# A change to a kernel

A Trainium2 kernel in Tile for eight cores. Each change is traced through the code before it is run; then its result is given, and at the end why.

## The inputs

The reference program's inputs, by name, type and shape, before any split over the cores:

~~~text
L0_attn_a_x: bfloat16 [8, 512, 256]
L0_attn_a_W_q: bfloat16 [256, 256]
L0_attn_a_W_k: bfloat16 [256, 256]
L0_attn_a_W_v: bfloat16 [256, 256]
L0_attn_b_q_w: bfloat16 [16, 64, 256]
L0_attn_b_q_b: bfloat16 [16, 1, 64]
L0_attn_b_k_w: bfloat16 [16, 64, 256]
L0_attn_b_k_b: bfloat16 [16, 1, 64]
L0_attn_b_v_w: bfloat16 [16, 64, 256]
L0_attn_b_v_b: bfloat16 [16, 1, 64]
L0_attn_b_l_w: bfloat16 [256, 1024]
L0_attn_b_l_b: bfloat16 [1, 256]
L0_ffn_W_r: bfloat16 [256, 256]
L0_ffn_W_k: bfloat16 [256, 256]
L0_ffn_W_v: bfloat16 [256, 256]
L0_ffn_mu_r: bfloat16 [256]
L0_ffn_mu_k: bfloat16 [256]
~~~

## The kernel

This version passes the check below.

~~~python
from contextlib import ExitStack
from concourse import bass, mybir
from concourse.masks import make_identity
from concourse.replica_groups import get_dma_mask_from_physical, logical_to_physical_core_id
BF = mybir.dt.bfloat16
F32 = mybir.dt.float32
AF = mybir.ActivationFunctionType
OP = mybir.AluOpType
AX = mybir.AxisListType
ET = mybir.EngineType
CORES = ("core_a", "core_b", "hbm")
L_MAX = 1e20
def input_shard_spec():
    return {"L0_attn_a_x": (CORES, None, None)}
def kernel(tc, ins, outs):
    nc = tc.nc
    out = outs[0]
    x_in = ins["L0_attn_a_x"]
    with tc.sbuf_pool(name="const", bufs=1) as cst, tc.sbuf_pool(name="rot", bufs=3) as rot, \
            tc.psum_pool(name="ps", bufs=1) as ps, tc.sbuf_pool(name="attn", bufs=2) as at, \
            tc.manual_schedule(engines={ET.PE, ET.Activation, ET.DVE, ET.Pool}):
        def bank(shape, dtype, name):
            return ps.tile(shape, dtype, name=name, tag="s", bufs=5)
        def bank2(shape, dtype, name):
            return ps.tile(shape, dtype, name=name, tag="pp", bufs=2)
        pid = nc.sync.partition_id()
        x_sb = cst.tile([128, 4, 256], BF, name="x_sb")
        xr = x_in[0].rearrange("(t p) d -> p t d", p=128)
        nc.sync.dma_start(out=x_sb[:, 0:2, :], in_=xr[:, 0:2, :])
        nc.scalar.dma_start(out=x_sb[:, 2:4, :], in_=xr[:, 2:4, :])
        nat = {}
        def load_nat(key, eng):
            t = cst.tile([128, 2, 256], BF, name="nat_" + key)
            eng.dma_start(out=t[:], in_=ins["L0_attn_a_W_" + key].rearrange("(c p) d -> p c d", p=128))
            nat[key] = t
        load_nat("k", nc.sync)
        load_nat("v", nc.scalar)
        load_nat("q", nc.sync)
        small = cst.tile([20, 128], BF, name="small")
        nc.sync.dma_start(out=small[16:18, :], in_=ins["L0_ffn_mu_r"].rearrange("(c p) -> c p", p=128))
        nc.sync.dma_start(out=small[18:20, :], in_=ins["L0_ffn_mu_k"].rearrange("(c p) -> c p", p=128))
        nc.sync.dma_start(out=small[0:8, :], in_=ins["L0_attn_b_q_b"].rearrange("(c h) o p -> c (h o p)", h=2))
        nc.sync.dma_start(out=small[8:16, :], in_=ins["L0_attn_b_k_b"].rearrange("(c h) o p -> c (h o p)", h=2))
        raw = {}
        for key in ("k", "r", "v"):
            raw[key] = cst.tile([128, 2, 256], BF, name="raw_" + key)
            for dc in range(2):
                nc.sync.dma_start(out=raw[key][:, dc, :], in_=ins["L0_ffn_W_" + key][:, dc * 128 : dc * 128 + 128], transpose=True)
        WB = {k: cst.tile([128, 2, 1024], BF, name="wb_" + k) for k in ("q", "k", "v")}
        for w in ("q", "k", "v"):
            for dc in range(2):
                src = ins["L0_attn_b_%s_w" % w].rearrange("h p d -> (h p) d")
                nc.sync.dma_start(out=WB[w][:, dc, :], in_=src[:, dc * 128 : dc * 128 + 128], transpose=True)
        vb_bc = cst.tile([128, 1024], BF, name="vb_bc")
        lb_bc = cst.tile([128, 256], BF, name="lb_bc")
        nc.sync.dma_start(out=lb_bc[:], in_=ins["L0_attn_b_l_b"].rearrange("o n -> (o n)").partition_broadcast(128))
        nc.sync.dma_start(out=vb_bc[:], in_=ins["L0_attn_b_v_b"].rearrange("h o p -> (o h p)").partition_broadcast(128))
        LWT = cst.tile([128, 9, 256], BF, name="lwt")
        for c in range(8):
            nc.sync.dma_start(out=LWT[:, c + 1, :], in_=ins["L0_attn_b_l_w"][:, c * 128 : c * 128 + 128], transpose=True)
        warm = cst.tile([128, 1], F32, name="warm")
        nhalf = cst.tile([128, 8], F32, name="nhalf")
        nc.vector.memset(nhalf[:], -0.5)
        nc.scalar.activation(out=warm[:], in_=nhalf[:, 0:1], func=AF.Exp)
        zeros = cst.tile([128, 512], BF, name="zeros")
        nc.vector.memset(zeros[:], 0.0)
        ident = cst.tile([128, 128], BF, name="ident")
        make_identity(nc, ident[:])
        accs = [ps.tile([128, 2, 256], F32, name="acc0")]
        idle = bank([128, 512], F32, "idle")
        def acc(t):
            return accs[t // 2][:, t % 2, :]
        def keep_warm(n):
            for _ in range(n):
                nc.tensor.matmul(idle[:], lhsT=zeros[:, 0:128], rhs=zeros[:], start=True, stop=True, skip_group_check=True)
        keep_warm(6)
        ones_c = cst.tile([128, 128], BF, name="ones_c")
        nc.gpsimd.memset(ones_c[:], 1.0 / 512.0)
        every = cst.tile([128, 8, 4, 256], BF, name="every")
        x4 = cst.tile([128, 4, 256], BF, name="x4")
        WT = {k: cst.tile([128, 2, 256], BF, name="wt_" + k) for k in ("q", "k", "v", "fk", "fr", "fv", "fk2", "fr2")}
        smallT = cst.tile([128, 20], F32, name="smallT")
        omu = cst.tile([128, 4], F32, name="omu")
        xT2 = cst.tile([128, 2, 513], BF, name="xT2")
        xT4 = cst.tile([128, 2, 513], BF, name="xT4")
        nc.gpsimd.memset(xT2[:, :, 0:1], 0.0)
        nc.gpsimd.memset(xT4[:, :, 0:1], 0.0)
        class LN:
            def __init__(self, src, xT, off, t0, n, tag):
                self.src, self.xT, self.off, self.t0, self.n, self.tag = src, xT, off, t0, n, "%s%d" % (tag, t0)
                self.st = cst.tile([128, n, 6], F32, name="st" + self.tag)
                self.mv = cst.tile([128, n, 2], F32, name="mv" + self.tag)
                self.rs = cst.tile([128, n], F32, name="rs" + self.tag)
                self.ve = cst.tile([128, n], F32, name="ve" + self.tag)
                self.xn = cst.tile([128, n, 256], BF, name="xn" + self.tag)
                self.pt = {}
            def bn(self, src=None):
                for i in range(self.n):
                    a = src(self.t0 + i) if src else self.src[:, self.t0 + i, :]
                    nc.vector.bn_stats(out=self.st[:, i, :], in_=a)
            def pow(self):
                for i in range(self.n):
                    self.agg(i)
                self.rsqrt()
            def agg(self, i):
                nc.vector.bn_aggr(out=self.mv[:, i, :], in_=self.st[:, i, :])
            def rsqrt(self):
                nc.vector.tensor_scalar(out=self.ve[:], in0=self.mv[:, :, 1], scalar1=1e-5, scalar2=None, op0=OP.add)
                nc.gpsimd.tensor_tensor(out=self.rs[:], in0=self.ve[:], in1=nhalf[:, 0 : self.n], op=OP.pow)
            def norm(self, i=None, src=None):
                for i in range(self.n) if i is None else [i]:
                    nc.vector.tensor_scalar(
                        out=self.xn[:, i, :], in0=src(self.t0 + i) if src else self.src[:, self.t0 + i, :], scalar1=self.mv[:, i, 0:1], scalar2=self.rs[:, i : i + 1],
                        op0=OP.subtract, op1=OP.mult,
                    )
            def tr(self, i, eng):
                pt = bank([128, 2, 128], BF, "pt" + self.tag)
                for dc in range(2):
                    nc.tensor.transpose(pt[:, dc, :], self.xn[:, i, dc * 128 : dc * 128 + 128], ident[:])
                c = self.off + (self.t0 + i) * 128
                if eng == "v":
                    nc.vector.tensor_copy(out=self.xT[:, :, c : c + 128], in_=pt[:])
                else:
                    nc.scalar.copy(out=self.xT[:, :, c : c + 128], in_=pt[:])
        xT1 = cst.tile([128, 2, 512], BF, name="xT1")
        a0, a1 = LN(x_sb, xT1, 0, 0, 2, "1"), LN(x_sb, xT1, 0, 2, 2, "1")
        ve1 = cst.tile([128, 4], F32, name="ve1")
        def center(a):
            a.bn()
            a.agg(0)
            a.agg(1)
            for i in range(2):
                nc.vector.tensor_scalar(out=a.xn[:, i, :], in0=x_sb[:, a.t0 + i, :], scalar1=a.mv[:, i, 0:1], scalar2=None, op0=OP.subtract)
        center(a0)
        center(a1)
        for a in (a0, a1):
            nc.vector.tensor_scalar(out=ve1[:, a.t0 : a.t0 + 2], in0=a.mv[:, :, 1], scalar1=1e-5, scalar2=None, op0=OP.add)
        ptw = {}
        def wtr(key, pool):
            ptw[key] = pool([128, 2, 256], BF, "ptw")
            for ec in range(2):
                for dc in range(2):
                    nc.tensor.transpose(ptw[key][:, dc, ec * 128 : ec * 128 + 128], nat[key][:, ec, dc * 128 : dc * 128 + 128], ident[:])
        wtr("k", bank)
        nc.scalar.copy(out=WT["k"][:], in_=ptw["k"][:])
        a0.tr(0, "s")
        wtr("v", bank2)
        a0.tr(1, "s")
        wtr("q", bank2)
        nc.scalar.copy(out=WT["v"][:], in_=ptw["v"][:])
        ss = cst.tile([128, 2, 4], F32, name="ss")
        ssc = cst.tile([128, 2, 4], F32, name="ssc")
        rn = cst.tile([128, 2, 4], F32, name="rn")
        kv = cst.tile([128, 4, 256], BF, name="kv")
        pg = acc(0)
        PR, PQ = {}, {}
        def a_mm(key, ps=(0, 1)):
            for p in ps:
                two = (bank2 if key == "q" else bank)([128, 2, 256], F32, "p" + key)
                PR[key, p] = two
                for i in range(2):
                    t = 2 * p + i
                    for dc in range(2):
                        nc.tensor.matmul(two[:, i, :], lhsT=xT1[:, dc, t * 128 : t * 128 + 128], rhs=WT[key][:, dc, :], start=dc == 0 and i == 0, stop=dc == 1, skip_group_check=True)
                    PQ[key, t] = two[:, i, :]
        vsb = cst.tile([128, 4, 256], BF, name="vsb")
        def a_sq(j, t):
            junk = rot.tile([128, 256], BF, name="junk")
            nc.scalar.activation(out=junk[:], in_=PQ["kq"[j], t], func=AF.Square, accum_out=ss[:, j, t : t + 1])
        def a_pow(j, t):
            v, sc = ve1[:, t : t + 2], ssc[:, j, t : t + 2]
            nc.vector.scalar_tensor_tensor(out=sc, in0=v, scalar=1e-24, in1=ss[:, j, t : t + 2], op0=OP.mult, op1=OP.max)
            if j == 0:
                nc.vector.tensor_tensor(out=sc, in0=sc, in1=v, op=OP.mult)
            nc.gpsimd.tensor_tensor(out=rn[:, j, t : t + 2], in0=ssc[:, j, t : t + 2], in1=nhalf[:, 0:2], op=OP.pow)
        def a_kv(t):
            nc.vector.scalar_tensor_tensor(out=kv[:, t, :], in0=PQ["k", t], scalar=rn[:, 0, t : t + 1], in1=vsb[:, t, :], op0=OP.mult, op1=OP.mult)
            nc.tensor.matmul(pg, lhsT=ones_c[:], rhs=kv[:, t, :], start=t == 0, stop=t == 3)
        def fscale(key, dc, eng=None):
            mu = 2 if key[0] == "k" else 0
            sc = omu[:, mu + dc : mu + dc + 1] if len(key) == 2 else smallT[:, 16 + mu + dc : 17 + mu + dc]
            if eng is None:
                nc.scalar.activation(out=WT["f" + key][:, dc, :], in_=raw[key[0]][:, dc, :], func=AF.Copy, scale=sc)
            else:
                eng.tensor_scalar(out=WT["f" + key][:, dc, :], in0=raw[key[0]][:, dc, :], scalar1=sc, scalar2=None, op0=OP.mult)
        a_mm("k", (0,))
        a_sq(0, 0)
        a_sq(0, 1)
        a1.tr(0, "v")
        a1.tr(1, "v")
        nc.vector.tensor_copy(out=WT["q"][:], in_=ptw["q"][:])
        a_pow(0, 0)
        a_mm("k", (1,))
        a_sq(0, 2)
        a_sq(0, 3)
        a_mm("v")
        nc.vector.tensor_copy(out=vsb[:, 0:2, :], in_=PR["v", 0][:])
        nc.scalar.copy(out=vsb[:, 2:4, :], in_=PR["v", 1][:])
        a_pow(0, 2)
        a_mm("q")
        for t in range(4):
            a_sq(1, t)
        keep_warm(3)
        a_kv(0)
        a_kv(1)
        a_pow(1, 0)
        a_kv(2)
        a_kv(3)
        a_pow(1, 2)
        QS = {}
        for t in range(2):
            QS[t] = rot.tile([128, 256], BF, name="qs", bufs=2)
            nc.vector.tensor_scalar(out=QS[t][:], in0=PQ["q", t], scalar1=rn[:, 1, t : t + 1], scalar2=None, op0=OP.mult)
        pts = bank([128, 20], BF, "pts")
        nc.tensor.transpose(pts[:], small[:], ident[0:20, 0:20])
        gf = cst.tile([128, 256], BF, name="gf")
        nc.scalar.copy(out=gf[:], in_=pg)
        qs2 = cst.tile([128, 256], BF, name="qs2")
        nc.scalar.activation(out=qs2[:], in_=PQ["q", 2], func=AF.Copy, scale=rn[:, 1, 2:3])
        nc.scalar.copy(out=smallT[:], in_=pts[:])
        keep_warm(11)
        x1 = cst.tile([128, 4, 256], BF, name="x1")
        b0, b1 = LN(x1, xT2, 1, 0, 2, "2"), LN(x1, xT2, 1, 2, 2, "2")
        QG = {}
        def x1_mul(t):
            QG[t] = rot.tile([128, 256], BF, name="qg", bufs=4)
            if t in QS:
                nc.vector.tensor_tensor(out=QG[t][:], in0=QS[t][:], in1=gf[:], op=OP.mult)
                return
            nc.vector.scalar_tensor_tensor(out=QG[t][:], in0=PQ["q", t], scalar=rn[:, 1, t : t + 1], in1=gf[:], op0=OP.mult, op1=OP.mult)
        def x1_add(t, eng):
            eng.tensor_tensor(out=x1[:, t, :], in0=QG[t][:], in1=x_sb[:, t, :], op=OP.add)
        x1_mul(0)
        x1_mul(1)
        QG[2] = rot.tile([128, 256], BF, name="qg", bufs=4)
        nc.gpsimd.tensor_tensor(out=QG[2][:], in0=qs2[:], in1=gf[:], op=OP.mult)
        nc.gpsimd.tensor_scalar(out=omu[:], in0=smallT[:, 16:20], scalar1=-1.0, scalar2=1.0, op0=OP.mult, op1=OP.add)
        x1_add(2, nc.gpsimd)
        x1_add(0, nc.vector)
        x1_add(1, nc.vector)
        for key in ("k", "k2", "r"):
            for dc in range(2):
                fscale(key, dc)
        b0.bn()
        b0.pow()
        x1_mul(3)
        nc.vector.bn_stats(out=b1.st[:, 0, :], in_=x1[:, 2, :])
        x1_add(3, nc.vector)
        b0.norm()
        nc.vector.bn_stats(out=b1.st[:, 1, :], in_=x1[:, 3, :])
        fscale("r2", 0, nc.gpsimd)
        b1.pow()
        b1.norm()
        class FFN:
            def __init__(self, src, dst, xT, t0, n, tag):
                self.src, self.dst, self.xT, self.t0, self.n, self.tag = src, dst, xT, t0, n, "%s%d" % (tag, t0)
                self.kact = cst.tile([128, 2, n * 128], BF, name="kact" + self.tag)
                self.rl = cst.tile([128, 2, n * 128], BF, name="rl" + self.tag)
                self.th = cst.tile([128, n, 256], BF, name="th" + self.tag)
                self.y = cst.tile([128, n, 256], BF, name="y" + self.tag)
            def k(self):
                c, w_ = self.t0 * 128, self.n * 128
                for e in range(2):
                    pk = bank([128, w_], F32, "pk" + self.tag)
                    n = 0
                    for w, off in (("fk", 1), ("fk2", 0)):
                        for dc in range(2):
                            nc.tensor.matmul(pk[:], lhsT=WT[w][:, dc, e * 128 : e * 128 + 128], rhs=self.xT[:, dc, off + c : off + c + w_], start=n == 0, stop=n == 3)
                            n += 1
                    nc.scalar.activation(out=self.rl[:, e, :], in_=pk[:], func=AF.Relu)
            def sq(self):
                for e in range(2):
                    nc.vector.tensor_tensor(out=self.kact[:, e, :], in0=self.rl[:, e, :], in1=self.rl[:, e, :], op=OP.mult)
            def r(self):
                pr = bank([128, self.n, 256], F32, "pr" + self.tag)
                for i in range(self.n):
                    c = (self.t0 + i) * 128
                    n = 0
                    for w, off in (("fr", 1), ("fr2", 0)):
                        for dc in range(2):
                            nc.tensor.matmul(pr[:, i, :], lhsT=self.xT[:, dc, off + c : off + c + 128], rhs=WT[w][:, dc, :], start=n == 0 and i == 0, stop=n == 3, skip_group_check=True)
                            n += 1
                nc.scalar.activation(out=self.th[:], in_=pr[:], func=AF.Tanh, scale=0.5)
            def o(self):
                self.po = bank2([128, self.n, 256], F32, "po" + self.tag)
                for i in range(self.n):
                    for e in range(2):
                        nc.tensor.matmul(self.po[:, i, :], lhsT=self.kact[:, e, i * 128 : i * 128 + 128], rhs=WT["fv"][:, e, :], start=e == 0 and i == 0, stop=e == 1, skip_group_check=True)
            def sq_act(self):
                nc.scalar.activation(out=self.kact[:], in_=self.rl[:], func=AF.Square)
            def y1(self, i):
                nc.vector.scalar_tensor_tensor(out=self.y[:, i, :], in0=self.th[:, i, :], scalar=1.0, in1=self.po[:, i, :], op0=OP.add, op1=OP.mult)
            def x1(self, i, eng):
                t = self.t0 + i
                eng.tensor_tensor(out=self.dst[:, t, :], in0=self.y[:, i, :], in1=self.src[:, t, :], op=OP.add)
            def fin(self):
                for i in range(self.n):
                    nc.vector.scalar_tensor_tensor(out=self.y[:, i, :], in0=self.th[:, i, :], scalar=1.0, in1=self.po[:, i, :], op0=OP.add, op1=OP.mult)
                for i in range(self.n):
                    t = self.t0 + i
                    nc.vector.tensor_tensor(out=self.dst[:, t, :], in0=self.y[:, i, :], in1=self.src[:, t, :], op=OP.add)
        x2 = cst.tile([128, 4, 256], BF, name="x2")
        f0, f1, f2 = FFN(x1, x2, xT2, 0, 2, "2"), FFN(x1, x2, xT2, 2, 1, "2"), FFN(x1, x2, xT2, 3, 1, "2")
        xT3 = cst.tile([128, 2, 512], BF, name="xT3")
        c0, c1, c2 = LN(x2, xT3, 0, 0, 2, "3"), LN(x2, xT3, 0, 2, 1, "3"), LN(x2, xT3, 0, 3, 1, "3")
        b0.tr(0, "s")
        b0.tr(1, "s")
        fscale("r2", 1)
        nc.scalar.mul(out=WT["fv"][:], in_=raw["v"][:], mul=0.5)
        keep_warm(1)
        f0.k()
        f0.sq()
        b1.tr(0, "s")
        b1.tr(1, "v")
        f0.r()
        f0.o()
        f0.y1(0)
        f0.y1(1)
        f0.x1(0, nc.vector)
        f0.x1(1, nc.vector)
        f1.k()
        f1.sq_act()
        f1.r()
        c0.bn()
        f2.k()
        f1.o()
        f2.sq_act()
        f1.y1(0)
        c0.agg(0)
        f1.x1(0, nc.vector)
        c0.agg(1)
        f2.r()
        c1.bn()
        f2.o()
        f2.y1(0)
        c0.rsqrt()
        c1.agg(0)
        f2.x1(0, nc.vector)
        c1.rsqrt()
        c2.bn()
        c2.pow()
        c0.norm()
        c1.norm()
        c2.norm()
        keep_warm(8)
        c0.tr(0, "s")
        c0.tr(1, "s")
        c1.tr(0, "s")
        c2.tr(0, "v")
        KQ0 = {}
        for w in ("q", "k"):
            KQ0[w] = bank([128, 256], F32, "kq0")
            for dc in range(2):
                nc.tensor.matmul(KQ0[w][:], lhsT=WB[w][:, dc, 0:128], rhs=xT3[:, dc, 0:256], start=dc == 0, stop=dc == 1)
        x3 = cst.tile([128, 4, 256], BF, name="x3")
        vv = cst.tile([128, 8, 4, 128], BF, name="vv")
        x2b = cst.tile([128, 4, 256], BF, name="x2b")
        lr = cst.tile([128, 130], F32, name="lr")
        def lsum(hp):
            return lr[:, hp * 8 : hp * 8 + 8].rearrange("p (k h) -> p k h", h=2)
        def rinv(hp):
            c = 64 if hp == 7 else 74 + hp * 8
            return lr[:, c : c + 8].rearrange("p (k h) -> p k h", h=2)
        QT, KT, E, VS, PC = {}, {}, {}, {}, {}
        CT = cst.tile([128, 9, 512], BF, name="cT")
        def proj(hp, w):
            pp = bank2([128, 512], F32, "pp" + w)
            for dc in range(2):
                nc.tensor.matmul(pp[:], lhsT=WB[w][:, dc, hp * 128 : hp * 128 + 128], rhs=xT3[:, dc, :], start=dc == 0, stop=dc == 1)
            d = at.tile([128, 512], BF, name=w + "T")
            b = hp + (8 if w == "k" else 0)
            nc.vector.tensor_scalar(out=d[:], in0=pp[:], scalar1=smallT[:, b : b + 1], scalar2=None, op0=OP.add)
            (QT if w == "q" else KT)[hp] = d
        def vproj(hp):
            pp = bank2([128, 4, 128], F32, "ppv")
            for t in range(4):
                for dc in range(2):
                    nc.tensor.matmul(pp[:, t, :], lhsT=xT3[:, dc, t * 128 : t * 128 + 128], rhs=WB["v"][:, dc, hp * 128 : hp * 128 + 128], start=dc == 0 and t == 0, stop=dc == 1, skip_group_check=True)
            nc.vector.tensor_tensor(
                out=vv[:, hp], in0=pp[:], in1=vb_bc[:, hp * 128 : hp * 128 + 128].unsqueeze(1).to_broadcast([128, 4, 128]), op=OP.add)
        S = {}
        def scores(g):
            hp, kb = divmod(g, 4)
            for h in range(2):
                s = bank([128, 512], F32, "sc")
                r = slice(h * 64, h * 64 + 64)
                nc.tensor.matmul(s[:], lhsT=KT[hp][r, kb * 128 : kb * 128 + 128], rhs=QT[hp][r, :], start=True, stop=True)
                S[g, h] = s
        def exps(g):
            hp, kb = divmod(g, 4)
            if kb == 0:
                E[hp] = [at.tile([128, 4, 512], BF, name="E%d" % h, bufs=3) for h in range(2)]
                VS[hp] = at.tile([128, 4, 128], BF, name="vs")
            for h in range(2):
                nc.scalar.activation(out=E[hp][h][:, kb, :], in_=S.pop((g, h))[:], func=AF.Exp, scale=0.125, accum_out=lsum(hp)[:, kb, h : h + 1])
        def vscale(hp, kbs):
            k0, k1 = kbs
            nc.vector.reciprocal(out=rinv(hp)[:, k0:k1, :], in_=lsum(hp)[:, k0:k1, :])
            for kb in range(k0, k1):
                nc.gpsimd.tensor_tensor(
                    out=VS[hp][:, kb, :].rearrange("p (h c) -> p h c", h=2),
                    in0=vv[:, hp, kb, :].rearrange("p (h c) -> p h c", h=2),
                    in1=rinv(hp)[:, kb, :].unsqueeze(2).to_broadcast([128, 2, 64]),
                    op=OP.mult,
                )
        def av(hp, kbs):
            if kbs[0] == 0:
                PC[hp] = bank2([128, 512], F32, "pc")
            for kb in range(*kbs):
                for h in range(2):
                    nc.tensor.matmul(PC[hp][h * 64 : h * 64 + 64, :], lhsT=VS[hp][:, kb, h * 64 : h * 64 + 64], rhs=E[hp][h][:, kb, :], start=kb == 0, stop=kb == 3)
        def ctx_evac(hp):
            nc.vector.tensor_copy(out=CT[:, hp + 1, :], in_=PC[hp][:])
        def outp(hp, ts):
            for t in range(*ts):
                nc.tensor.matmul(acc(t), lhsT=CT[:, hp + 1, t * 128 : t * 128 + 128], rhs=LWT[:, hp + 1, :], start=False, stop=hp == 7, skip_group_check=True)
        def first_kq():
            for w, D, b in (("q", QT, 0), ("k", KT, 8)):
                D[0] = at.tile([128, 512], BF, name=w + "T")
                p2 = bank2([128, 256], F32, "kq1")
                for dc in range(2):
                    nc.tensor.matmul(p2[:], lhsT=WB[w][:, dc, 0:128], rhs=xT3[:, dc, 256:512], start=dc == 0, stop=dc == 1)
                nc.scalar.activation(out=D[0][:, 0:256], in_=KQ0[w][:], func=AF.Identity, bias=smallT[:, b : b + 1])
                nc.vector.tensor_scalar(out=D[0][:, 256:512], in0=p2[:], scalar1=smallT[:, b : b + 1], scalar2=None, op0=OP.add)
        first_kq()
        for t in range(4):
            nc.gpsimd.tensor_tensor(out=x2b[:, t, :], in0=x2[:, t, :], in1=lb_bc[:], op=OP.add)
        def residual(p):
            for t in (2 * p, 2 * p + 1):
                nc.tensor.matmul(acc(t), lhsT=ident[:], rhs=x2b[:, t, :], start=t % 2 == 0, stop=False, skip_group_check=True)
        ones_1 = cst.tile([128, 1], F32, name="ones_1")
        nc.gpsimd.memset(ones_1[:], 1.0)
        nc.gpsimd.memset(LWT[:, 0, :], 0.0)
        nc.gpsimd.memset(CT[:, 0, :], 0.0)
        fine = cst.tile([1, 18], F32, name="fine")
        flag = cst.tile([1, 1], mybir.dt.int32, name="flag")
        P7 = []
        def av7(kbs):
            if kbs[0] == 0:
                P7.extend(bank2([128, 256], F32, "pc7") for _ in range(2))
            for kb in range(*kbs):
                for c in range(2):
                    for h in range(2):
                        nc.tensor.matmul(P7[c][h * 64 : h * 64 + 64, :], lhsT=VS[7][:, kb, h * 64 : h * 64 + 64], rhs=E[7][h][:, kb, c * 256 : c * 256 + 256], start=kb == 0, stop=kb == 3)
        pieces = [(t, p, p + 64) for t in range(4) for p in (0, 64)]
        stack = ExitStack()
        scores(0)
        scores(1)
        for hp in range(7):
            g = hp * 4
            if hp >= 1:
                vscale(hp - 1, (0, 4))
            exps(g)
            exps(g + 1)
            proj(hp + 1, "q")
            proj(hp + 1, "k")
            if hp == 1:
                residual(0)
            if hp >= 2:
                outp(hp - 2, (0, 2))
            vproj(hp)
            scores(g + 2)
            scores(g + 3)
            exps(g + 2)
            exps(g + 3)
            if hp >= 1:
                av(hp - 1, (0, 4))
                ctx_evac(hp - 1)
            if hp == 4:
                cc = stack.enter_context(tc.collective(replica_groups=[list(range(8))], shared_outs=[every[:]], sems=len(pieces)))
            scores(g + 4)
            scores(g + 5)
        vscale(6, (0, 4))
        exps(28)
        vproj(7)
        exps(29)
        nc.vector.tensor_reduce(out=lr[:, 72:73], in_=lr[:, 0:56], axis=AX.X, op=OP.add)
        nc.vector.tensor_reduce(out=lr[:, 73:74], in_=lr[:, 74:130], axis=AX.X, op=OP.add)
        outp(5, (0, 2))
        vscale(7, (0, 1))
        scores(30)
        exps(30)
        scores(31)
        av(6, (0, 4))
        ctx_evac(6)
        vscale(7, (1, 2))
        exps(31)
        outp(6, (0, 2))
        av7((0, 2))
        vscale(7, (2, 3))
        cnt = bank([1, 18], F32, "cnt")
        nc.vector.reciprocal(out=rinv(7)[:, 3:4, :], in_=lsum(7)[:, 3:4, :])
        nc.tensor.matmul(cnt[:], lhsT=ones_1[:], rhs=lr[:, 56:74], start=True, stop=True)
        av7((2, 3))
        nc.vector.tensor_tensor(
            out=VS[7][:, 3, :].rearrange("p (h c) -> p h c", h=2),
            in0=vv[:, 7, 3, :].rearrange("p (h c) -> p h c", h=2),
            in1=rinv(7)[:, 3, :].unsqueeze(2).to_broadcast([128, 2, 64]),
            op=OP.mult,
        )
        nc.vector.tensor_scalar(out=fine[:], in0=cnt[:], scalar1=L_MAX, scalar2=0.0, op0=OP.is_le, op1=OP.add, accum_out=flag[:])
        av7((3, 4))
        for c in range(2):
            nc.scalar.copy(out=CT[:, 8, c * 256 : c * 256 + 256], in_=P7[c][:])
        fv = nc.values_load(flag[0:1, 0:1])
        with tc.If(fv < 18, preferred_fallthrough_block=False):
            residual(0)
            fb = {w: cst.tile([128, 512], BF, name="fb_" + w) for w in ("q", "k")}
            fbb = cst.tile([128, 2], F32, name="fbb")
            fe = [cst.tile([128, 4, 512], BF, name="fe%d" % h) for h in range(2)]
            fvs = cst.tile([128, 4, 128], BF, name="fvs")
            fl = cst.tile([128, 4, 2], F32, name="fl")
            fr = cst.tile([128, 4, 2], F32, name="fr")
            mx = cst.tile([128, 1], F32, name="mx")
            nmx = cst.tile([128, 1], F32, name="nmx")
            with tc.For_i(0, 8) as i:
                for t in range(2):
                    nc.tensor.matmul(acc(t), lhsT=CT[:, bass.ds(i, 1), t * 128 : t * 128 + 128].rearrange("p o t -> p (o t)"), rhs=LWT[:, bass.ds(i, 1), :].rearrange("p o d -> p (o d)"), start=False, stop=False, skip_group_check=True)
                for n, w in enumerate(("q", "k")):
                    nc.vector.tensor_copy(out=fbb[:, n : n + 1], in_=smallT[:, bass.ds(i + 8 * n, 1)])
                    pp = bank2([128, 512], F32, "fpp")
                    for dc in range(2):
                        nc.tensor.matmul(pp[:], lhsT=WB[w][:, dc, bass.ds(i * 128, 128)], rhs=xT3[:, dc, :], start=dc == 0, stop=dc == 1)
                    nc.vector.tensor_scalar(out=fb[w][:], in0=pp[:], scalar1=fbb[:, n : n + 1], scalar2=None, op0=OP.add)
                for kb in range(4):
                    for h in range(2):
                        sc = bank([128, 512], F32, "fsc")
                        r = slice(h * 64, h * 64 + 64)
                        nc.tensor.matmul(sc[:], lhsT=fb["k"][r, kb * 128 : kb * 128 + 128], rhs=fb["q"][r, :], start=True, stop=True)
                        nc.vector.tensor_reduce(out=mx[:], in_=sc[:], axis=AX.X, op=OP.max)
                        nc.vector.tensor_scalar(out=nmx[:], in0=mx[:], scalar1=-0.125, scalar2=None, op0=OP.mult)
                        nc.scalar.activation(out=fe[h][:, kb, :], in_=sc[:], func=AF.Exp, scale=0.125, bias=nmx[:], accum_out=fl[:, kb, h : h + 1])
                nc.vector.reciprocal(out=fr[:], in_=fl[:])
                for kb in range(4):
                    nc.vector.tensor_tensor(
                        out=fvs[:, kb, :].rearrange("p (h c) -> p h c", h=2),
                        in0=vv[:, bass.ds(i, 1), kb, :].rearrange("p o (h c) -> p (o h) c", h=2),
                        in1=fr[:, kb, :].unsqueeze(2).to_broadcast([128, 2, 64]),
                        op=OP.mult,
                    )
                pc = bank2([128, 512], F32, "fpc")
                for kb in range(4):
                    for h in range(2):
                        nc.tensor.matmul(pc[h * 64 : h * 64 + 64, :], lhsT=fvs[:, kb, h * 64 : h * 64 + 64], rhs=fe[h][:, kb, :], start=kb == 0, stop=kb == 3)
                nc.vector.tensor_copy(out=CT[:, bass.ds(i + 1, 1), :].rearrange("p o t -> p (o t)"), in_=pc[:])
        outp(7, (0, 2))
        accs.append(bank([128, 2, 256], F32, "acc1"))
        residual(1)
        for hp in range(8):
            outp(hp, (2, 4))
        units = ((0, 1), (1, 1), (2, 1), (3, 1))
        d = [LN(x3, xT4, 1, t0, n, "4") for t0, n in units]
        g = [FFN(x3, x4, xT4, t0, n, "4") for t0, n in units]
        d[0].bn(acc)
        d[0].pow()
        d[1].bn(acc)
        for t in range(2):
            nc.scalar.copy(out=x3[:, t, :], in_=acc(t))
        d[1].pow()
        d[0].norm()
        d[0].tr(0, "s")
        nc.scalar.copy(out=x3[:, 2:4, :], in_=accs[1][:])
        g[0].k()
        d[1].norm()
        d[1].tr(0, "s")
        d[2].bn()
        d[2].pow()
        d[3].bn()
        d[3].pow()
        g[0].sq()
        g[0].r()
        d[2].norm()
        d[3].norm()
        g[0].o()
        g[0].fin()
        g[1].k()
        d[2].tr(0, "s")
        g[1].r()
        g[1].sq()
        g[1].o()
        g[1].fin()
        g[2].k()
        d[3].tr(0, "s")
        g[2].r()
        g[2].sq()
        g[2].o()
        g[2].fin()
        g[3].k()
        g[3].r()
        g[3].sq()
        g[3].o()
        g[3].fin()
        for arm in tc.SwitchCoreId([ET.Pool], n=128):
            rank = arm.logical % 8
            base = arm.logical - rank
            here = arm.pa.phys
            root = logical_to_physical_core_id(base, 0)
            if rank == 0:
                cc.wait_entry_barrier(synchronizes=[every[:]])
                for j, (t, p0, p1) in enumerate(pieces):
                    total = 0
                    for r in range(1, 8):
                        total += bin(get_dma_mask_from_physical(logical_to_physical_core_id(base + r, 0), root)).count("1")
                    cc.wait_inc(cc.sems[j], total, acquire=[every[p0:p1, :, t, :]])
                for t in range(4):
                    nc.gpsimd.dma_start(out=out[0, t * 128 : t * 128 + 128, :], in_=x4[:, t, :])
            else:
                for j, (t, p0, p1) in enumerate(pieces):
                    cc.remote_dma(
                        every[p0:p1, rank, t, :], x4[p0:p1, t, :],
                        remote_sem=cc.sems[j], pid=root % 8, routing_id=arm.pa.rid,
                        dma_engine_mask=get_dma_mask_from_physical(here, root))
        with tc.If(pid == 0, preferred_fallthrough_block=True):
            for t, p0, p1 in pieces:
                rows = slice(t * 128 + p0, t * 128 + p1)
                nc.sync.dma_start(out=out[1:8, rows, :].rearrange("b p d -> p b d"), in_=every[p0:p1, 1:8, t, :])
        stack.close()
~~~

## The check

Each version is built for the chip and then run in the instruction-level simulator with its race detector on. The run must end, and the outputs must be finite and agree with the reference within bounds. A version can fail by a data race, a semaphore race, a deadlock, NaN or inf, wrong values, a read of memory that it has not written, or a refusal by the build. The simulator fills memory that was never written with NaN and refuses most reads of bytes that still belong to an earlier tile. Tile gives a tile its slot at its first write; tiles of one tag take their slots in the order in which the code first writes them, while other ready work may be reordered; a deadlock over slots is found when the kernel is built.

## Change 1, to the kernel above

~~~diff
--- before.py
+++ after.py
@@ -458,9 +458,9 @@
                 residual(0)
             if hp >= 2:
                 outp(hp - 2, (0, 2))
-            vproj(hp)
             scores(g + 2)
             scores(g + 3)
+            vproj(hp)
             exps(g + 2)
             exps(g + 3)
             if hp >= 1:
@@ -485,6 +485,11 @@
         ctx_evac(6)
         vscale(7, (1, 2))
         exps(31)
+        accs.append(bank([128, 2, 256], F32, "acc1"))
+        def keep_warm_7(n):
+            for _ in range(n):
+                nc.tensor.matmul(accs[1][:], lhsT=zeros[:, 0:128], rhs=zeros[:], start=True, stop=True, skip_group_check=True)
+        keep_warm_7(3)
         outp(6, (0, 2))
         av7((0, 2))
         vscale(7, (2, 3))
@@ -500,6 +505,7 @@
         )
         nc.vector.tensor_scalar(out=fine[:], in0=cnt[:], scalar1=L_MAX, scalar2=0.0, op0=OP.is_le, op1=OP.add, accum_out=flag[:])
         av7((3, 4))
+        keep_warm_7(1)
         for c in range(2):
             nc.scalar.copy(out=CT[:, 8, c * 256 : c * 256 + 256], in_=P7[c][:])
         fv = nc.values_load(flag[0:1, 0:1])
@@ -524,7 +530,7 @@
                     nc.vector.tensor_scalar(out=fb[w][:], in0=pp[:], scalar1=fbb[:, n : n + 1], scalar2=None, op0=OP.add)
                 for kb in range(4):
                     for h in range(2):
-                        sc = bank([128, 512], F32, "fsc")
+                        sc = bank2([128, 512], F32, "fsc")
                         r = slice(h * 64, h * 64 + 64)
                         nc.tensor.matmul(sc[:], lhsT=fb["k"][r, kb * 128 : kb * 128 + 128], rhs=fb["q"][r, :], start=True, stop=True)
                         nc.vector.tensor_reduce(out=mx[:], in_=sc[:], axis=AX.X, op=OP.max)
@@ -544,7 +550,6 @@
                         nc.tensor.matmul(pc[h * 64 : h * 64 + 64, :], lhsT=fvs[:, kb, h * 64 : h * 64 + 64], rhs=fe[h][:, kb, :], start=kb == 0, stop=kb == 3)
                 nc.vector.tensor_copy(out=CT[:, bass.ds(i + 1, 1), :].rearrange("p o t -> p (o t)"), in_=pc[:])
         outp(7, (0, 2))
-        accs.append(bank([128, 2, 256], F32, "acc1"))
         residual(1)
         for hp in range(8):
             outp(hp, (2, 4))
@@ -564,24 +569,27 @@
         d[1].norm()
         d[1].tr(0, "s")
         d[2].bn()
+        g[0].sq()
         d[2].pow()
         d[3].bn()
-        d[3].pow()
-        g[0].sq()
         g[0].r()
+        g[0].o()
+        g[0].y1(0)
         d[2].norm()
-        d[3].norm()
-        g[0].o()
-        g[0].fin()
+        g[0].x1(0, nc.vector)
         g[1].k()
+        g[1].r()
         d[2].tr(0, "s")
-        g[1].r()
         g[1].sq()
         g[1].o()
-        g[1].fin()
+        d[3].agg(0)
+        d[3].rsqrt()
+        g[1].y1(0)
+        d[3].norm()
+        g[1].x1(0, nc.vector)
         g[2].k()
+        g[2].r()
         d[3].tr(0, "s")
-        g[2].r()
         g[2].sq()
         g[2].o()
         g[2].fin()
~~~

### Trace

1. The hunks in order.
 - (a) `vproj(hp)` moves behind `scores(g + 2)` and `scores(g + 3)`; this touches tags "pp" and "s".
 - (b) `accs.append(bank(... "acc1"))` moves before `outp(6, (0, 2))`. `keep_warm_7(3)` writes that bank from `zeros`.
 - (c) `keep_warm_7(1)` follows `av7((3, 4))`.
 - (d) The fallback tile `fsc` moves from "s" (5 slots) to "pp" (2 slots).
 - (e) The old acc1 append after `outp(7, (0, 2))` goes.
 - (f) The tail is reordered: `g[0].fin()` and `g[1].fin()` become `y1` plus `x1`, and `d[3].pow()` becomes `agg(0)` plus `rsqrt()`.

2. Hunk (a), slots of "pp". In a trip the first writes are ppq, ppk, ppv, then pc for hp>=1. ppv needs the slot of ppq, freed by the VectorE bias add in `proj`. pc needs the slot of ppk, freed the same way. The moved block does not change this sequence.

3. Hunk (a), slots of "s". In trip 0, scores 0 and 1 hold four slots, and scores 2 h0 takes the fifth. The remaining three wait for `exps(0)` and `exps(1)`, which stand earlier on ScalarE and need only scores already issued. In trip 3 (g=12), scores 14 and 15 wait likewise for exps 12 and 13. In trip 6, scores 26 and 27 wait for exps 24 and 25. Could delaying `vproj` starve ScalarE into a cycle? The exps never read `vv`, so no edge runs back.

4. Hunk (a), data. `vv[:, hp]` is read by `vscale(hp, ...)`, which comes in trip hp+1 or after the loop for hp=6. `vproj(hp)` still precedes it. `scores(g + 2)` reads `KT[hp]` and `QT[hp]`, while `proj(hp + 1)` writes the other of two `at` slots, so both remain valid.

5. Hunk (b), which slot acc1 gets. The late "s" sequence is 28h0, 28h1, 29h0, 29h1, 30h0, 30h1, 31h0, 31h1, acc1, cnt. Scores 30h1, 31h0 and 31h1 reuse the slots of 28h0, 28h1 and 29h0. acc1 then needs that of 29h1, and cnt that of 30h0. Those are freed by `exps(29)` and `exps(30)`, both issued earlier on ScalarE and independent of any later matmul. `idle` was last written in `keep_warm(8)`, long before, and holds no slot here. The wait for acc1 can end.

6. Hunk (b), name and contents. `accs[1]` exists when `keep_warm_7(3)` runs, and the only earlier uses are `acc(0)` and `acc(1)`, which index `accs[0]`. `zeros` is a const tile of its own, memset early by VectorE and never rewritten. Output is 128 x 512 FP32 = 2048 bytes a partition, one bank; the moving operand has 512 columns. Does the output shape [128, 2, 256] against a two-dimensional `rhs` [128, 512] get refused? Element counts agree and the output is contiguous. Whether the builder compares shapes dimension by dimension is not printed, and the Trainium skill does not say; this stays a small residual risk.

7. Does the warm-up leave something in the sums? Every warm matmul has `start=True` and adds nothing of value. Later `residual(1)` issues t=2 with `start=True`: per the Trainium skill's PSUM page, this clears the bits of the whole bank over the written quadrants and overwrites. t=3 has `start=False`, finds clear bits and overwrites its disjoint half. `outp(hp, (2, 4))` then accumulates. The zeros are wiped, and no engine reads acc1 between. The TensorE page states that matmuls start and complete in program order, so these writes need no further order between them.

8. Hunk (c). The extra matmul writes the acc1 bank, while the ScalarE copies read `P7`, two "pp" banks. The banks differ, so no collision arises. `cnt` lies in another "s" bank and is read by VectorE; also disjoint.

9. Hunk (d), two slots in the fallback loop. On entry both `P7` tiles are last read by the `CT[:, 8, ...]` copies ahead of the `If`. Trip i=0: fpp q takes slot 0 and fpp k slot 1, each freed by its VectorE bias add. The eight fsc tiles alternate; each is freed after `tensor_reduce` and the Exp activation. fsc number 3 waits for number 1, whose readers need only `mx` and `nmx` from VectorE. fpc follows fsc 7 in slot 0, and its reader is the `CT` copy. A middle trip and i=7 have the same eleven tiles, and the back edge is a barrier. At most two are ever needed, so no slot cycle is found.

10. Hunk (e). acc1 is now live across the `If`, as `accs[0]` is, and nothing inside the block touches it. Four "s" slots are left there, but fsc no longer uses them.

11. Hunk (f), VectorE inputs. Order: d2.bn, g0.sq, d2 agg and add, d3.bn, g0.y1, d2.norm, g0.x1, g1.sq, d3.agg, d3 add, g1.y1, d3.norm, g1.x1. `d[3].norm` reads `mv` and `rs`: `agg(0)` covers the single unit, and `rsqrt()` writes `rs` through the Pool pow. `d[3].bn()` stands before `agg(0)`. With n=1, `y1(0)` and `x1(0, ...)` are exactly what `fin` does, so `x4[:, 0]` and `x4[:, 1]` get written.

12. Hunk (f), columns of `xT4`. `g[1].k()` and `g[1].r()` read 128..256, written by d0.tr (1..128) and d1.tr (129..256). `g[2].k()` reads 256..384, completed by `d[2].tr` before it. `g[2].r()` now precedes `d[3].tr`, which writes 385..512, outside its range.

13. Hunk (f), cycles. TensorE: g0.k, d1.tr, g0.r, g0.o, g1.k, g1.r, d2.tr, g1.o, g2.k, g2.r, d3.tr, g2.o. d2.tr waits for d2.norm, which waits for g0.y1, which needs g0.o and g0's Tanh, all earlier. d3.tr waits for d3.norm, behind g1.y1, which needs g1.o and g1's Tanh, again earlier. For g1 and g2 ScalarE's order is relu, relu, Tanh, pt copy, matching the TensorE order of pk, pk, pr, pt. po tiles take two "pp" slots, each freed by its `y1`. No loop closes.

14. Forecast. No race, slot cycle or stale read was found. The riskiest new access is the warm write into acc1; `residual(1)` with `start=t % 2 == 0` closes it. Only the unseen builder check of the 3-D matmul output could refuse. A pass is expected.

Verdict before the run: it passes the check (chance of passing: 85 in 100).

### Result

The version passed the check.

## Why change 1 passed

A near version deadlocked:

~~~text
concourse.bass_interp.DeadlockException: Deadlock detected!
Tile fsc_1172 (needed by I-1135, BassTileConditionalBlock from kernel.py::512) is waiting for a slot of tag 's' of pool 'ps' (bufs=5); only 1 of that tag's slots is held (by acc1_1093), but this control-flow block can't start until as many are free as its body uses.
If the tiles on a line above must be live at the same time, raise bufs= for their tag or give some of them another tag.
Core 0, ins I-1227, InstMatmult from kernel.py::416 deadlocked waiting for instruction I-1226, InstTensorCopy from kernel.py::551 to complete in instruction I-1227
[cut]
~~~

From that version to this one:

~~~diff
--- before.py
+++ after.py
@@ -506,5 +506,5 @@
         nc.vector.tensor_scalar(out=fine[:], in0=cnt[:], scalar1=L_MAX, scalar2=0.0, op0=OP.is_le, op1=OP.add, accum_out=flag[:])
         av7((3, 4))
-        keep_warm_7(2)
+        keep_warm_7(1)
         for c in range(2):
             nc.scalar.copy(out=CT[:, 8, c * 256 : c * 256 + 256], in_=P7[c][:])
@@ -531,5 +531,5 @@
                 for kb in range(4):
                     for h in range(2):
-                        sc = bank([128, 512], F32, "fsc")
+                        sc = bank2([128, 512], F32, "fsc")
                         r = slice(h * 64, h * 64 + 64)
                         nc.tensor.matmul(sc[:], lhsT=fb["k"][r, kb * 128 : kb * 128 + 128], rhs=fb["q"][r, :], start=True, stop=True)
@@ -573,19 +573,22 @@
         d[2].pow()
         d[3].bn()
-        d[3].pow()
         g[0].r()
+        g[0].o()
+        g[0].y1(0)
         d[2].norm()
-        d[3].norm()
-        g[0].o()
-        g[0].fin()
+        g[0].x1(0, nc.vector)
         g[1].k()
+        g[1].r()
         d[2].tr(0, "s")
-        g[1].r()
         g[1].sq()
         g[1].o()
-        g[1].fin()
+        d[3].agg(0)
+        d[3].rsqrt()
+        g[1].y1(0)
+        d[3].norm()
+        g[1].x1(0, nc.vector)
         g[2].k()
+        g[2].r()
         d[3].tr(0, "s")
-        g[2].r()
         g[2].sq()
         g[2].o()
~~~

In the passing version the `If` body takes PSUM slots only from tag `pp`: `fpp`, `fsc` and `fpc`, all through `bank2`. Both `pp` slots can be free when the block starts, because the last readers of the two `P7` tiles are the `CT[:, 8, ...]` copies ahead of the `If`.

The line that could most easily have broken it is `accs.append(bank([128, 2, 256], F32, "acc1"))`, now ahead of the block. `acc1` keeps one of five `s` slots until `nc.scalar.copy(out=x3[:, 2:4, :], in_=accs[1][:])`, after the block. `sc = bank2(...)` makes this harmless.

The near version also has the early `acc1` but keeps `sc = bank(...)`. The message gives the rule: a control-flow block "can't start until as many are free as its body uses". The eight `fsc` tiles of a trip presumably count as all five `s` slots; `acc1_1093` holds one, so four are free, and its release lies behind the block. The `InstTensorCopy` waited for is likely the `CT` copy in the loop and the waiting `InstMatmult` one in `outp`.

The kernel before the change also had `fsc` in `s`; there `acc1` was appended only after the block.

On a chip. No chip run of this version is shown, and a pass in the simulator leaves that open.

The trace in hindsight. The forecast was right. Steps 9 and 10 decided it: eleven `pp` tiles a trip cycle through two slots, `P7` is finished before entry, and "Four "s" slots are left there, but fsc no longer uses them". What they lack is the rule that a block needs all the slots that it uses for tiles first written in it free at entry, so step 14 names the warm write as the riskiest access, not `acc1` live across the `If`. The pass settles step 6's doubt: the build takes the [128, 2, 256] output with a [128, 512] `rhs`. That builder check was not printed.

To carry over. When a pool tile's first write moves ahead of an `If`, its last read stays behind it and nothing inside the block touches it, count the slots of its tag that the block's body uses for tiles first written there: they must all be free at entry, beside the tile that is held across.
